# A change to a kernel

A Trainium2 kernel in raw Bass. Each change is traced through the code before it is run; then its result is given, and at the end why.

## The inputs

From the reference program:

~~~python
kernel_name = 'mk_adaln_ffn_d2_seqx_r8_3b3c16'
~~~

The reference program's inputs, by name, type and shape:

~~~text
x: float32 [32, 32, 256]
itok_B_0_7: int32 [32]
L0_cond_weights: float32 [8, 32, 32]
L0_ffn_Wr: float32 [8, 256]
L0_ffn_Wg: float32 [8, 176, 256]
L0_ffn_Wu: float32 [8, 176, 256]
L0_ffn_Wd: float32 [8, 256, 176]
L1_cond_Wg: float32 [256, 1024]
L1_cond_Wu: float32 [256, 1024]
L1_cond_Wd: float32 [1024, 256]
L1_cond_Ag: float32 [8, 256, 16]
L1_cond_Bg: float32 [8, 16, 1024]
L1_cond_Au: float32 [8, 256, 16]
L1_cond_Bu: float32 [8, 16, 1024]
L1_cond_Ad: float32 [8, 1024, 16]
L1_cond_Bd: float32 [8, 16, 256]
L1_ffn_router_w: float32 [16, 256]
L1_ffn_w_gate: float32 [16, 256, 176]
L1_ffn_w_up: float32 [16, 256, 176]
L1_ffn_w_down: float32 [16, 176, 256]
L1_ffn_sh_gate: float32 [256, 704]
L1_ffn_sh_up: float32 [256, 704]
L1_ffn_sh_down: float32 [704, 256]
L1_ffn_sh_gate_w: float32 [256, 1]
~~~

## The kernel

This version passes the check below. Parts that the changes do not touch are left out, as marked.

~~~python
from contextlib import ExitStack
import numpy as np
import concourse.bass as bass
from concourse import mybir
F32 = mybir.dt.float32
F32R = mybir.dt.float32r
BF16 = mybir.dt.bfloat16
I32 = mybir.dt.int32
U32 = mybir.dt.uint32
ALU = mybir.AluOpType
ACT = mybir.ActivationFunctionType
AX_X = mybir.AxisListType.X
P = 128
H = 256
KH = H // P
B, S = 32, 32
N = B * S
NT = N // P
HALF = N // 2
BG = P // S
SUBJ = 8
RANK = 16
I_EXP = 176
GRP = 16
GPE = I_EXP // GRP
E0, K0 = 8, 2
CAP = max(1, int(1.25 * (N * 2 / E0)))
E1, K1 = 16, 4
I_SH = 704
LOGIT1 = E1 + 2
I_COND = 1024
L0, COND, SH = 0, 1, 2
STAGES = (L0, COND, SH)
NC = {L0: E0 * I_EXP // P, COND: I_COND // P, SH: -(-I_SH // P)}
C0 = {st: sum(NC[o] for o in STAGES if o < st) for st in STAGES}
SLOT_TILES = N * K1 // P + E1 - 1
RING = 4
AHEAD = RING + 2
HALF_I = I_EXP // 2
GU_N = 2 * I_EXP
SLOT_COLS = SLOT_TILES + SLOT_TILES % 2
VALUES = 3
ROUTE_N = VALUES * SLOT_COLS
KIN = {st: KH + (st == COND) for st in STAGES}
MOUT = {st: KH + (st == COND) for st in STAGES}
WIDTH = {st: (2 * KIN[st] + MOUT[st]) * P for st in STAGES}
WMAX = max(WIDTH.values())
SH_TAIL = I_SH - (NC[SH] - 1) * P
assert 2 * SH_TAIL == P
SM_A = 0
SM_BD = SM_A + KH * 2 * P
SM_SPLIT = SM_BD + H
SM_R0 = 0
SM_R1 = SM_R0 + KH * E0
R_N = SM_R1 + KH * LOGIT1
WD_CUTS = (0, NT * ROUTE_N // (2 * H), -(-NT * (2 * ROUTE_N + SLOT_COLS) // (2 * H)), E1)
WD_EXPERTS = ((WD_CUTS[2], WD_CUTS[3]), (WD_CUTS[0], WD_CUTS[1]), (WD_CUTS[1], WD_CUTS[2]))
CS_ID, CS_TRI, CS_N = 0, P, 2 * P
CI_IOTA, CI_BLK, CI_AD = 0, E1, E1 + BG
CI_N = CI_AD + 4
CT_LT, CT_THR = 0, E1 * E1
CT_ROW = CT_THR + NT
CT_TILE = CT_ROW + P
CT_TOK = CT_TILE + SLOT_COLS
CT_N = CT_TOK + NT
W1_PIECES = NC[COND]
W1_EXP = E1 // W1_PIECES
SPLIT_EXP = 2
W1_SPLITS = E1 // SPLIT_EXP
def build(nc, d):
    with ExitStack() as ctx:
        def sb(name, shape, dt=F32):
            return ctx.enter_context(nc.sbuf_tensor(name, shape, dt))
        def sem(name):
            return ctx.enter_context(nc.semaphore(name))
        cst = sb("cst", [P, CS_N])
        cst0 = sb("cst0", [P, CI_N])
# ... lines 78 to 81 left out
        cst1 = sb("cst1", [P, CT_N])
        def sb_under(name, shape, dt):
            with nc.sbuf_tensor(name, shape, dt) as store:
                return store
        w1_raw = sb_under("w1_raw", [P, E1 * GU_N], F32)
        w1_lo = sb("w1_lo", [P, E1 * GU_N], F32R)
        w1_gu1 = sb("w1_gu1", [P, E1 * GU_N])
        oh_val_store = sb_under("oh_val_store", [P, 2 * NT * ROUTE_N], F32R)
        w1_dn = sb("w1_dn", [P, E1 * 2 * H])
        def carve(store, sizes):
            at, parts_of = 0, []
            for n in sizes:
                parts_of.append(store[:, at:at + n])
                at += n
            return parts_of
        comb_b0, comb_b1, combT, small = carve(w1_raw, [N, N, N, SM_SPLIT])
        wsel8, wblk, *prod = carve(w1_gu1, [NT * S * SUBJ, NT * P] + [HALF] * 4)
        wsel8 = wsel8.rearrange("p (t d j) -> p t d j", t=NT, d=S)
        wblk = wblk.rearrange("p (t b d) -> p t b d", t=NT, b=BG)
        comb_b = [comb_b0, comb_b1]
        x_tok, la = carve(w1_dn[:, WD_CUTS[2] * 2 * H:], [NT * H, 2 * N])
        _, oh_tile = carve(w1_dn, [2 * NT * ROUTE_N, NT * SLOT_COLS])
        x_tok = x_tok.rearrange("p (t h) -> p t h", t=NT)
        zeros = la
        la = la.rearrange("p (j n) -> p j n", j=2)
# ... lines 107 to 109 left out
        routers = sb("routers", [P, R_N])
        wsub = sb("wsub", [P, SUBJ, S])
        xT = sb("xT", [P, KH, N])
# ... lines 113 to 117 left out
        idx_t = sb("idx_t", [P, NT])
# ... lines 119 to 125 left out
        r_sum = sb("r_sum", [P, NT])
        r_rec = sb("r_rec", [P, NT])
        r_gate = sb("r_gate", [P, NT, E1])
        r_top = sb("r_top", [P, NT, 8])
        r_idx = sb("r_idx", [P, NT, 8], U32)
        r_idf = sb("r_idf", [P, NT, 8])
        r_oh = sb("r_oh", [P, K1, NT, E1])
        r_ohb = sb("r_ohb", [P, K0, NT, E0], BF16)
        r_kept = sb("r_kept", [P, K1, NT, E1])
        comb = sb("comb", [P, NT, E0])
        sg = sb("sg", [P, NT])
        sgT = sb("sgT", [NT, P])
        sg_b = sb("sg_b", [P, N])
        multi = sb("multi", [P, NT, E1], BF16)
        r_cmp = sb("r_cmp", [P, E1, E1])
        r_thr = sb("r_thr", [P, E1, NT])
        tiles = sb("tiles", [P, E1])
        ahead = sb("ahead", [P, E1])
        upto = sb("upto", [P, E1])
        first = sb("first", [P, E1])
# ... lines 146 to 183 left out
        def bank(name):
            return ctx.enter_context(nc.psum_tensor(name, [P, 512], F32))
        Y = [[bank(f"y{m}{s}") for s in range(2)] for m in range(KH)]
        GU = [[bank(f"gu{s}{j}") for j in range(2)] for s in range(2)]
        HA = GU[1]
        logit_ps, rank_ps, combT_ps = GU[1][0], Y[0][1], Y[1]
        ROUTE, turn_ps = GU[1]
        at = np.cumsum([0, NT * LOGIT1, NT * E1, E1, ROUTE_N])
        logit1_ps, rank1_ps, count_ps, slot_ps = (ROUTE[:, a:b] for a, b in zip(at[:-1].tolist(), at[1:].tolist()))
        xgT_ps = [GU[1][1][:, i * H:(i + 1) * H] for i in range(2)]
        gu_ps = [GU[0][i][:, 0:GU_N] for i in range(2)]
        hidT_ps = [GU[1][0][0:HALF_I, i * H:(i + 1) * H] for i in range(2)]
        out_ps = [Y[0][i][:, 0:H] for i in range(2)]
        s_in = {k: sem("in_" + k) for k in ("cst", "idx", "small", "wsub", "xtok0", "xtok1", "xT", "cst0", "cst1", "routers", "idx_t")}
        s_raw = [sem(f"raw_landed{i}") for i in range(2)]
        s_comb = [sem(f"comb_landed{i}") for i in range(2)]
        s_scr = sem("scratch_written")
        s_zero, s_yb = sem("zeros_ready"), sem("y_b_zeroed")
        s_w1, s_w1d = sem("w1_gate_up_landed"), sem("w1_down_landed")
        s_w1h, s_w1l = sem("w1_hi_ready"), sem("w1_lo_ready")
        s_x2t, s_x2c, s_x2 = sem("x2_turned"), sem("x2_in_sbuf"), sem("x2_in_dram")
        s_ohs, s_slot, s_ids = sem("slot_onehots"), sem("slots_done"), sem("ids_ready")
        s_sgp, s_sgt = sem("sg_turned"), sem("sg_turned_sbuf")
# ... lines 207 to 223 left out
        s_hh, s_hl = sem("hid_hi_done"), sem("hid_lo_done")
        s_chain = sem("dve_chain")
        s_soh, s_ws8 = sem("subjects_ready"), sem("half_selected")
        s_blk, s_xc = sem("wblk_ready"), sem("cond0_done")
        s_x1 = sem("x1_ready")
        s_actf, s_acth, s_actl = sem("act_f_ready"), sem("act_hi_ready"), sem("act_lo_ready")
        s_cb16 = sem("consts_ready")
        s_logit, s_lgc, s_rlg, s_exp = sem("logits_done"), sem("logits_read"), sem("shifted_ready"), sem("exp_done")
        s_oh, s_rank = sem("onehot_ready"), sem("rank_done")
        s_cmb, s_cmbT, s_cmbS = sem("comb_ready"), sem("combT_done"), sem("combT_in_sbuf")
        s_la, s_lam, s_lah, s_lal = sem("lora_done"), sem("lora_masked"), sem("lora_hi"), sem("lora_lo")
        s_bd, s_ha = sem("cond_done"), sem("lora_down_done")
        s_own = sem("experts_compared")
        s_gated, s_res = sem("shared_gated"), sem("residual_out")
        block = ctx.enter_context(nc.Block())
        def half(s):
            return slice(s * HALF, (s + 1) * HALF)
        COMB0 = [16 * len({r // I_EXP for r in range(c * P, (c + 1) * P)}) for c in range(2)]
        def pair(st, n, s):
            return GU[s if st == L0 or isinstance(n, int) and n == 2 * C0[COND] + 1 else 0]
        def run_tiles(eng, step):
            body = (SLOT_TILES - RING - AHEAD) // RING
            for i in range(RING):
                step(i, i)
            with eng.Fori(0, body) as r:
                for j in range(RING):
                    step(RING + j + RING * r, j)
            for i in range(RING + RING * body, SLOT_TILES):
                step(i, i % RING)
        def gu_cols(st):
            return slice(0, 2 * KIN[st] * P)
        def split_cols(q):
            return slice(q * SPLIT_EXP * GU_N, (q + 1) * SPLIT_EXP * GU_N)
        def dn_cols(st):
            return slice(2 * KIN[st] * P, WIDTH[st])
        def select_subject(eng, t):
            dim = [P, t.stop - t.start, S, SUBJ]
            return eng.tensor_tensor(wsel8[:, t], wsub[:].rearrange("p s d -> p d s").unsqueeze(1).broadcast_to(dim),
                                     subj_oh[:, t].unsqueeze(2).broadcast_to(dim), ALU.mult)
        def rows(tail):
            return slice(SH_TAIL if tail else 0, P)
        def tile(i):
            return bass.ds(i, 1)
        def isa(i, lo):
            return not isinstance(i, int) or i >= lo
        def below(i, hi):
            return not isinstance(i, int) or i < hi
        def run_chunks(eng, st, first, last, chunk):
            pairs = (last - first) // 2
            if pairs > 1:
                with eng.Fori(0, pairs) as i:
                    for k in range(2):
                        chunk(C0[st] + first + k + 2 * i, (C0[st] + first + k) % 2)
                first += 2 * pairs
            for c in range(first, last):
                chunk(C0[st] + c, (C0[st] + c) % 2)
        def wait_pos(eng, s, v):
            if not isinstance(v, int) or v > 0:
                eng.wait_ge(s, v)
        @block.sync
        def _(sp):
            sp.dma_start(idx_ti[:], d["idx_t"]).then_inc(s_in["idx_t"], 16)
            sp.dma_start(cst0[:], d["cst0"]).then_inc(s_in["cst0"], 16)
            sp.dma_start(wsub[:], d["wsub"]).then_inc(s_in["wsub"], 16)
            sp.dma_start(x_tok[:, 0:NT // 2], d["x_tok"][:, 0:NT // 2]).then_inc(s_in["xtok0"], 16)
            sp.dma_start(x_tok[:, NT // 2:], d["x_tok"][:, NT // 2:]).then_inc(s_in["xtok1"], 16)
            def raw(st, c, par):
                wait_pos(sp, s_w, c - 1)
                sp.dma_start(w_raw[par][:, 0:WIDTH[st]], d["w"][st][bass.ds(c - C0[st], 1)]
                             .rearrange("a p n -> (a p) n")).then_inc(s_raw[par], 16)
            def raw_first(st):
                for c in range(C0[st], C0[st] + 2):
                    raw(st, c, c % 2)
            def combs(st, c, par):
                wait_pos(sp, s_h, 2 * c - 2)
                sp.dma_start(comb_b[par][:],
                             d["scr"][bass.ds((c - C0[st]) * (P // GRP), P // GRP)]
                             .unsqueeze(1).broadcast_to([P // GRP, GRP, N])).then_inc(s_comb[par], 16)
            raw_first(L0)
            sp.dma_start(idx_i[:], d["idx"].broadcast_to([P, B])).then_inc(s_in["idx"], 16)
            sp.dma_start(cst[:], d["cst"]).then_inc(s_in["cst"], 16)
            sp.dma_start(routers[:], d["routers"]).then_inc(s_in["routers"], 16)
            sp.dma_start(small, d["small"]).then_inc(s_in["small"], 16)
            for c in range(2, 4):
                raw(L0, c, c % 2)
            sp.dma_start(xT[:], d["xT"]).then_inc(s_in["xT"], 16)
            sp.wait_ge(s_cmbS, 1)
            for c in range(2):
                for e in range(E0):
                    a, b = (min(max(r - c * P, 0), P) for r in (e * I_EXP, (e + 1) * I_EXP))
                    if a < b:
                        sp.dma_start(comb_b[c][a:b], combT[e:e + 1, :].unsqueeze(1).broadcast_to([1, b - a, N])
                                     ).then_inc(s_comb[c], 16)
            sp.dma_start(d["scr"].rearrange("(e g) n -> e g n", g=GPE),
                         combT[0:E0, :].unsqueeze(1).broadcast_to([E0, GPE, N])).then_inc(s_scr, 16)
            sp.wait_ge(s_scr, 16)
            def l0_chunk(c, par):
                combs(L0, c, par)
                raw(L0, c + 2, par)
            run_chunks(sp, L0, 2, NC[L0] - 2, l0_chunk)
            for c in range(NC[L0] - 2, NC[L0]):
                combs(L0, c, c % 2)
            sp.dma_start(cst1[:], d["cst1"]).then_inc(s_in["cst1"], 16)
            sp.wait_ge(s_zero, 1)
            sp.dma_start(d["y_b"].rearrange("(p t) h -> p (t h)", p=P), zeros).then_inc(s_yb, 16)
            raw_first(COND)
            sp.wait_ge(s_h, 2 * NC[L0])
            def w1_piece(k):
                n = W1_EXP * GU_N
                for j, w in enumerate((w1_raw, w1_gu1)):
                    sp.dma_start(w[:, bass.ds(k * n, n)], d["w1_gu"][:, bass.ds(j * E1 * GU_N + k * n, n)]
                                 ).then_inc(s_w1, 16)
            def cond_chunk(c, par):
                raw(COND, c, par)
                w1_piece(c - C0[COND])
# ... lines 339 to 349 left out
            def w1_dn_piece(k):
                w = slice(*(e * 2 * H for e in WD_EXPERTS[k]))
                sp.dma_start(w1_dn[0:HALF_I, w], d["w1_dn"][:, w]).then_inc(s_w1d, 16)
            w1_dn_piece(0)
            sp.wait_ge(s_sgt, 1)
# ... lines 355 to 372 left out
        def _(pool):
            nc.gpsimd.memset(zeros, 0.0).then_inc(s_zero, 1)
            pool.wait_ge(s_in["wsub"], 16)
            pool.wait_ge(s_soh, 1)
            select_subject(nc.gpsimd, slice(NT // 2, NT)).then_inc(s_ws8, 1)
            def low(st, c, par):
                for rounded, split, w in ((s_whi, s_wg, gu_cols(st)), (s_whd, s_w, dn_cols(st))):
                    pool.wait_ge(rounded, c + 1)
                    nc.gpsimd.tensor_tensor(w_lo[par][:, w], w_raw[par][:, w], w_hi[par][:, w].bitcast(F32),
                                            ALU.subtract).then_inc(split, 1)
            low(L0, 0, 0)
            low(L0, 1, 1)
# ... lines 385 to 391 left out
            def w1_low(q):
                pool.wait_ge(s_w1h, q + 1)
                w = split_cols(q)
                nc.gpsimd.tensor_tensor(w1_lo[:, w], w1_raw[:, w], w1_hi[:, w].bitcast(F32),
                                        ALU.subtract).then_inc(s_w1l, 1)
# ... lines 397 to 401 left out
            def hold(sem_of, v):
                pool.wait_ge(sem_of, v)
                pool.sem_inc(s_held, 1)
            def gather(i, j):
                hold(t_get, i + 1)
                nc.gpsimd.indirect_dma_start(xg[j], None, d["x2"], bass.IndirectOffsetOnAxis(ap=get[j][:], axis=0)
                                             ).then_inc(t_in[j], 16)
# ... lines 409 to 419 left out
            def step(i, j):
                scatter(i, j)
                if below(i, SLOT_TILES - AHEAD):
                    gather(i + AHEAD, (j + AHEAD) % RING)
# ... lines 424 to 434 left out
        def _(act):
            A = nc.scalar
            def round_gate_up(st, c, par):
                act.wait_ge(s_raw[par], 8 * (c - par) + 16)
                wait_pos(act, s_d if st == COND else s_u, 2 * c - 2)
                w = gu_cols(st)
                A.activation(w_hi[par][:, w], w_raw[par][:, w], ACT.Copy).then_inc(s_whi, 1)
            def round_down(st, c, par):
                wait_pos(act, s_d, 2 * c - 2)
                w = dn_cols(st)
                A.activation(w_hi[par][:, w], w_raw[par][:, w], ACT.Copy).then_inc(s_whd, 1)
            def round_weights(st, c, par):
                round_gate_up(st, c, par)
                round_down(st, c, par)
            def silu_of(st, n, s, tail=False):
                act.wait_ge(*((s_u, n + 1) if tail else (s_g, n + 1)))
                wait_pos(act, s_prod, n - 1)
                gate = pair(st, n, s)[s if tail else 0][0:SH_TAIL if tail else P]
                A.activation(silu[s][rows(tail)], gate, ACT.Silu).then_inc(s_silu, 1)
            def hid_high(st, n, s, tail=False):
                if st == L0:
                    act.wait_ge(s_h, n + 1)
                else:
                    act.wait_ge(s_prod, n + 1)
                wait_pos(act, s_d, n - 1)
                A.activation(hid_hi[s][rows(tail)], hid[s][rows(tail)], ACT.Copy).then_inc(s_hh, 1)
            def chunk_of(st, nxt=None):
                def chunk(c, par):
# ... lines 463 to 467 left out
                return chunk
            def units(st, first):
                run_chunks(act, st, first, NC[st] - 1, chunk_of(st))
                c = C0[st] + NC[st] - 1
                chunk_of(st, st + 1)(c, c % 2)
            round_weights(L0, 0, 0)
            round_weights(L0, 1, 1)
            for s in range(2):
                act.wait_ge(s_xc, s + 1)
                for m in range(KH):
                    A.activation(act_f[:, m, half(s)], Y[m][s][:], ACT.Copy).then_inc(s_actf, 1)
            for s in range(2):
                for m in range(KH):
                    act.wait_ge(s_actf, s * KH + m + 1)
                    A.activation(act_hi[:, m, half(s)], act_f[:, m, half(s)], ACT.Copy).then_inc(s_acth, 1)
            act.wait_ge(s_rlg, 1)
            A.activation(r_ex[:, :, 0:E0], r_lg[:, :, 0:E0], ACT.Exp).then_inc(s_exp, 1)
            for n in range(4):
                silu_of(L0, n, n % 2)
                if n == 2:
                    round_gate_up(L0, 2, 0)
            for n in range(4):
                hid_high(L0, n, n % 2)
            round_down(L0, 2, 0)
            units(L0, 2)
            for s in range(2):
                for m in range(KH):
                    act.wait_ge(s_x1, s * KH + m + 1)
                    A.activation(act_hi[:, m, half(s)], xT[:, m, half(s)], ACT.Copy).then_inc(s_acth, 1)
            for s in range(2):
                for j in range(2):
                    act.wait_ge(s_lam, 2 * s + j + 1)
                    A.activation(la_hi[:, j, half(s)], la[:, j, half(s)], ACT.Copy).then_inc(s_lah, 1)
            chunk_of(COND)(C0[COND], C0[COND] % 2)
            units(COND, 1)
            for s in range(2):
                act.wait_ge(s_lam, 4 + s + 1)
                A.activation(la_hi[:, 0, half(s)], la[:, 0, half(s)], ACT.Copy).then_inc(s_lah, 1)
            for s in range(2):
                act.wait_ge(s_bd, s + 1)
                for m in range(KH):
                    A.activation(act_hi[:, m, half(s)], Y[m][s][:], ACT.Copy).then_inc(s_acth, 1)
            for s in range(2):
                for m in range(KH):
                    act.wait_ge(s_actl, 4 * KH + s * KH + m + 1)
                    A.activation(act_f[:, m, half(s)], Y[m][s][:], ACT.Copy).then_inc(s_actf, 1)
            c = C0[SH]
            def turned(b):
                act.wait_ge(s_x2t, b + 1)
                A.activation(x_tok[:, 2 * b:2 * b + 2].rearrange("p t h -> p (t h)"), turn_ps[:],
                             ACT.Copy).then_inc(s_x2c, 1)
            def turned_in(i, par):
                act.wait_ge(t_xT, i + 1)
                if isa(i, 2):
                    act.wait_ge(t_gu, i - 1)
                A.activation(xgT_hi[par][:], xgT_ps[par][:, 0:P], ACT.Copy).then_inc(t_xh, 1)
                A.activation(xgT_1[par][:], xgT_ps[par][:, P:2 * P], ACT.Copy).then_inc(t_xTs, 1)
            def w1_high(q):
                if q == 0:
                    act.wait_ge(s_w1, 16 * KH * W1_PIECES)
                w = split_cols(q)
                A.activation(w1_hi[:, w], w1_raw[:, w], ACT.Copy).then_inc(s_w1h, 1)
            for n in range(2 * NC[SH]):
                s, k = n % 2, c + n // 2
# ... lines 532 to 538 left out
                if n == 0:
                    act.wait_ge(s_rlg, 2)
                    A.activation(r_ex[:], r_lg[:], ACT.Exp).then_inc(s_exp, 1)
                elif n <= 4:
                    turned(n - 1)
                elif n == 5:
                    act.wait_ge(s_sgp, 1)
                    A.activation(sgT[:], turn_ps[0:NT, 0:P], ACT.Copy).then_inc(s_sgt, 1)
                if 1 <= n <= W1_SPLITS:
                    w1_high(n - 1)
            def step(i, j):
                par = j % 2
                act.wait_ge(t_gu, i + 1)
                if isa(i, 2):
                    act.wait_ge(t_hd, i - 1)
                A.activation(t_silu[par], gu_ps[par][:, 0:I_EXP], ACT.Silu).then_inc(t_act, 1)
                if below(i, SLOT_TILES - 1):
                    turned_in(i + 1, 1 - par)
                if isinstance(i, int) and 1 <= i < 3:
                    act.wait_ge(s_bt, i)
                    for b in range(2):
                        t = (i - 1) * NT // 2 + 2 * b
                        A.activation(base[:, t:t + 2].rearrange("p t h -> p (t h)"), Y[b][i - 1][:],
                                     ACT.Copy).then_inc(s_bc, 1)
            run_tiles(act, step)
        @block.vector
        def _(dve):
            count = [0]
            def chain(ins):
                count[0] += 1
                ins.then_inc(s_chain, 1)
                dve.wait_ge(s_chain, count[0])
            V = nc.vector
            blkm = cst0[:, CI_BLK:CI_BLK + BG]
            dve.wait_ge(s_in["idx_t"], 16)
            chain(V.tensor_copy(idx_t[:], idx_ti[:]))
            dve.wait_ge(s_in["cst0"], 16)
            V.tensor_tensor(subj_oh[:], cst0[:, CI_IOTA:CI_IOTA + SUBJ].unsqueeze(1).broadcast_to([P, NT, SUBJ]),
                            idx_t[:].unsqueeze(2).broadcast_to([P, NT, SUBJ]), ALU.is_equal).then_inc(s_soh, 1)
            dve.wait_ge(s_soh, 1)
            dve.wait_ge(s_in["wsub"], 16)
            for q in range(4):
                t = slice(q * NT // 4, (q + 1) * NT // 4)
# ... lines 582 to 586 left out
                dim = [P, NT // 4, BG, S]
                V.tensor_tensor(wblk[:, t], wsel[:, t].unsqueeze(2).broadcast_to(dim),
                                blkm.unsqueeze(1).unsqueeze(3).broadcast_to(dim), ALU.mult).then_inc(s_blk, 1)
            dve.wait_ge(s_in["idx"], 16)
            chain(V.tensor_copy(idx_f[:], idx_i[:]))
            V.tensor_scalar(lmask[:], idx_f[:], cst0[:, CI_AD:CI_AD + 1], None, ALU.is_equal).then_inc(s_cb16, 1)
            dve.wait_ge(s_in["cst"], 16)
            V.tensor_copy(tri[:], cst[:, CS_TRI:CS_TRI + P]).then_inc(s_cb16, 1)
            V.memset(ones[:], 1.0).then_inc(s_cb16, 1)
            def act_low(base, src):
                for s in range(2):
                    for m in range(KH):
                        dve.wait_ge(s_acth, base + s * KH + m + 1)
                        V.tensor_tensor(act_lo[:, m, half(s)], src(m, s), act_hi[:, m, half(s)].bitcast(F32),
                                        ALU.subtract).then_inc(s_actl, 1)
            def shift(lg, ne):
                chain(V.reduce_max(r_max[:], lg, axis=AX_X))
                return V.tensor_tensor(r_lg[:, :, 0:ne], lg, r_max[:].unsqueeze(2).broadcast_to([P, NT, ne]),
                                       ALU.subtract)
            def softmax(ne, j):
                dve.wait_ge(s_exp, j)
                chain(V.reduce_sum(r_sum[:], r_ex[:, :, 0:ne], axis=AX_X))
                chain(V.reciprocal(r_rec[:], r_sum[:]))
                chain(V.tensor_tensor(r_gate[:, :, 0:ne], r_ex[:, :, 0:ne],
                                      r_rec[:].unsqueeze(2).broadcast_to([P, NT, ne]), ALU.mult))
# ... lines 612 to 619 left out
                chain(ins)
                chain(V.tensor_copy(r_idf[:], r_idx[:]))
            def onehot(out, ne, k):
                iota = cst0[:, CI_IOTA:CI_IOTA + ne].unsqueeze(1).broadcast_to([P, NT, ne])
                return V.tensor_tensor(out[:, k, :, 0:ne], iota,
                                       r_idf[:, :, k].unsqueeze(2).broadcast_to([P, NT, ne]), ALU.is_equal)
            def comb_out():
                for s in range(2):
                    dve.wait_ge(s_cmbT, s + 1)
                    ins = V.tensor_copy(combT[0:E0, half(s)], combT_ps[s][0:E0, :])
                ins.then_inc(s_cmbS, 1)
            def product(st, n, s, out, tail=False):
                dve.wait_ge(s_u, n + 1)
                dve.wait_ge(s_silu, n + 1)
                up = pair(st, n, s)[s if tail else 1]
                V.tensor_tensor(out[rows(tail)], silu[s][rows(tail)], up[rows(tail)], ALU.mult).then_inc(s_prod, 1)
            def weigh(st, c, par, s, src):
                dve.wait_ge(s_prod, 2 * c + s + 1)
                dve.wait_ge(s_comb[par], 8 * (c - par) + COMB0[par])
                V.tensor_tensor(hid[s][:], src[:], comb_b[par][:, half(s)], ALU.mult).then_inc(s_h, 1)
            def hid_low(n, s, tail=False):
                dve.wait_ge(s_hh, n + 1)
                wait_pos(dve, s_d, n - 1)
                V.tensor_tensor(hid_lo[s][rows(tail)], hid[s][rows(tail)], hid_hi[s][rows(tail)].bitcast(F32),
                                ALU.subtract).then_inc(s_hl, 1)
            def unit(st, c, par, s, tail=False):
                n = 2 * c + s
                product(st, n, s, prod[s] if st == L0 else hid[s], tail)
                if st == L0:
                    weigh(st, c, par, s, prod[s])
                hid_low(n, s, tail)
            def units(st, first):
                run_chunks(dve, st, first, NC[st], lambda c, par: [unit(st, c, par, s) for s in range(2)])
            act_low(0, lambda m, s: act_f[:, m, half(s)])
            dve.wait_ge(s_logit, 1)
            shift(logit_ps[:, 0:NT * E0].rearrange("p (t e) -> p t e", t=NT), E0).then_inc(s_rlg, 1)
            softmax(E0, 1)
            top(E0)
            onehot(r_ohb, E0, 0)
            onehot(r_ohb, E0, 1).then_inc(s_oh, 1)
            product(L0, 0, 0, prod[0])
            dve.wait_ge(s_oh, 1)
            dve.wait_ge(s_rank, 1)
            rank = rank_ps[:, 0:K0 * NT * E0].rearrange("p (k t e) -> p k t e", k=K0, t=NT)
            for k in range(K0):
                ins = V.scalar_tensor_tensor(out=r_kept[:, k, :, 0:E0], in0=rank[:, k], scalar=float(CAP),
                                             in1=r_ohb[:, k], op0=ALU.is_le, op1=ALU.mult)
            chain(ins)
            for k in range(K0):
                ins = V.tensor_tensor(r_oh[:, k, :, 0:E0], r_kept[:, k, :, 0:E0],
                                      r_top[:, :, k].unsqueeze(2).broadcast_to([P, NT, E0]), ALU.mult)
            chain(ins)
            V.tensor_tensor(comb[:, :, 0:E0], r_oh[:, 0, :, 0:E0], r_oh[:, 1, :, 0:E0], ALU.add).then_inc(s_cmb, 1)
            comb_out()
            product(L0, 1, 1, prod[1])
            product(L0, 2, 0, prod[2])
            for s in range(2):
                weigh(L0, 0, 0, s, prod[s])
            for s in range(2):
                hid_low(s, s)
            product(L0, 3, 1, prod[3])
            dve.wait_ge(s_hl, 2)
            for s in range(2):
                weigh(L0, 1, 1, s, prod[2 + s])
            for s in range(2):
                hid_low(2 + s, s)
            units(L0, 2)
            dve.wait_ge(s_in["xT"], 16)
            for s in range(2):
                dve.wait_ge(s_d, 2 * C0[COND] - 1 + s)
                for m in range(KH):
                    V.tensor_tensor(xT[:, m, half(s)], xT[:, m, half(s)], Y[m][s][:], ALU.add).then_inc(s_x1, 1)
                for m in range(KH):
                    dve.wait_ge(s_acth, 4 + s * KH + m + 1)
                    V.tensor_tensor(act_lo[:, m, half(s)], xT[:, m, half(s)], act_hi[:, m, half(s)].bitcast(F32),
                                    ALU.subtract).then_inc(s_actl, 1)
            dve.wait_ge(s_yb, 16)
            dve.wait_ge(s_cb16, 3)
            def keep_adapter(j, s, ps):
                mask = lmask[:, s * B // 2:(s + 1) * B // 2].unsqueeze(2).broadcast_to([P, B // 2, S])
                V.tensor_tensor(la[:, j, half(s)].rearrange("p (b t) -> p b t", t=S),
                                ps[:].rearrange("p (b t) -> p b t", t=S), mask, ALU.mult).then_inc(s_lam, 1)
            def lora_low(j, s, done):
                dve.wait_ge(s_lah, done)
                V.tensor_tensor(la_lo[:, j, half(s)], la[:, j, half(s)], la_hi[:, j, half(s)].bitcast(F32),
                                ALU.subtract).then_inc(s_lal, 1)
            for s in range(2):
                for j in range(2):
# ... lines 708 to 734 left out
            chain(V.tensor_tensor(r_kept[:, 1], r_oh[:, 2], r_oh[:, 3], ALU.add))
            V.tensor_tensor(multi[:], r_kept[:, 0], r_kept[:, 1], ALU.add).then_inc(s_oh, 1)
            V.tensor_scalar(r_max[:], r_ex[:, :, E1], 1.0, None, ALU.add)
            chain(V.tensor_scalar(r_sum[:], r_sum[:], 1e-9, None, ALU.max))
            V.reciprocal(sg[:], r_max[:]).then_inc(s_cmb, 1)
            chain(V.reciprocal(r_rec[:], r_sum[:]))
            chain(V.tensor_tensor(r_top[:, :, 0:K1], r_top[:, :, 0:K1],
# ... lines 742 to 776 left out
            def slot_rows(k):
                if k >= 2:
                    dve.wait_ge(s_slot, k - 1)
                V.tensor_tensor(oh_row[k % 2], cst1[:, CT_ROW:CT_ROW + P].unsqueeze(1).broadcast_to([P, NT, P]),
                                row_k[:, k].unsqueeze(2).broadcast_to([P, NT, P]), ALU.is_equal)
# ... lines 782 to 800 left out
            def tokens(i, j):
                if isa(i, RING):
                    dve.wait_ge(t_xT, i - RING + 1)
                V.tensor_scalar(get[j][:], get_f[:, tile(i)], 1.0, None, ALU.mult).then_inc(t_get, 1)
# ... lines 805 to 813 left out
            def turned_low(i, par):
                dve.wait_ge(t_xTs, i + 1)
                V.tensor_tensor(xgT_lo[par][:], xgT_ps[par][:, 0:P], xgT_hi[par][:].bitcast(F32),
                                ALU.subtract).then_inc(t_xl, 1)
# ... lines 818 to 825 left out
            def gate_shared(s):
                dve.wait_ge(s_sgb, 16)
                dve.wait_ge(s_d, 2 * (C0[SH] + NC[SH]) - 1 + s)
                for m in range(KH):
                    V.tensor_tensor(gated[s][:, m], Y[m][s][:], sg_b[:, half(s)], ALU.mult).then_inc(s_gated, 1)
            def add_x1(s):
                dve.wait_ge(s_gated, KH * (s + 1))
                for m in range(KH):
                    V.tensor_tensor(xT[:, m, half(s)], xT[:, m, half(s)], gated[s][:, m], ALU.add).then_inc(s_res, 1)
            gate_shared(0)
            def hidden(i, par):
                dve.wait_ge(t_act, i + 1)
                if isa(i, 2):
                    dve.wait_ge(t_hT, i - 1)
                V.tensor_tensor(t_hid[par], t_silu[par], gu_ps[par][:, I_EXP:GU_N], ALU.mult).then_inc(t_hd, 1)
# ... lines 841 to 846 left out
            def turned_hidden(i, par):
                dve.wait_ge(t_hT, SLOT_TILES if not below(i, SLOT_TILES - 2) else i + 1)
                if isa(i, 2):
                    dve.wait_ge(t_dn, i - 1)
                V.tensor_copy(t_hidT[par][:].rearrange("p k n -> p (k n)"), hidT_ps[par]).then_inc(t_hTs, 1)
# ... lines 852 to 871 left out
        def _(pe):
            T = nc.tensor
            def mm3(out, w, x, start, stop):
                T.matmul(out, w[0], x[0], start=start, stop=False)
                T.matmul(out, w[0], x[1], start=False, stop=False)
                return T.matmul(out, w[1], x[0], start=False, stop=stop)
            def parts(t, *ix):
                return tuple(a[ix] for a in t)
            ACTV, SMALL, LA = (act_hi, act_lo), (small_hi, small_lo), (la_hi, la_lo)
            A = slice(None)
            for s in range(2):
                pe.wait_ge(s_in[f"xtok{s}"], 16)
                for t in range(s * NT // 2, (s + 1) * NT // 2):
                    pe.wait_ge(s_blk, t // 2 + 1)
# ... lines 886 to 889 left out
            def logits(ps, done, off, ne):
                pe.wait_ge(s_in["routers"], 16)
                for t in range(NT):
                    if t % 4 == 0:
                        pe.wait_ge(s_actf, done + (t // 4 + 1) * KH)
                    for k in range(KH):
                        last = T.matmul(ps[:, t * ne:(t + 1) * ne], act_f[:, k, t * P:(t + 1) * P],
                                        routers[:, off + k * ne:off + (k + 1) * ne], start=k == 0, stop=k == KH - 1)
                last.then_inc(s_logit, 1)
            eye = cst[:, CS_ID:CS_ID + P]
            def comb_transposed():
                pe.wait_ge(s_cmb, 1)
                for t in range(NT):
                    ins = T.transpose(combT_ps[t // 4][0:E0, (t % 4) * P:(t % 4 + 1) * P], comb[:, t], eye)
                    if t % 4 == 3:
                        ins.then_inc(s_cmbT, 1)
            def ranks():
                pe.wait_ge(s_cb16, 3)
                pe.wait_ge(s_oh, 1)
                oh = r_ohb[:].rearrange("p k t e -> p (k t e)")
                total = K0 * NT * E0
                T.matmul(rank_ps[:, 0:total], tri[:], oh, start=True, stop=False)
                for b in range(1, K0 * NT):
                    last = T.matmul(rank_ps[:, b * E0:total], ones[:], oh[:, 0:total - b * E0], start=False,
                                    stop=b == K0 * NT - 1)
                last.then_inc(s_rank, 1)
            def gate_up(st, c, par, s, lora=False, between=None, tail=False):
                n, K = 2 * c + s, KIN[st]
                back = 2 if st == L0 or tail and s == 1 else 1
                if s == 0:
                    pe.wait_ge(s_wg, c + 1)
                if not (lora and s == 1):
                    wait_pos(pe, s_silu, n + 1 - back)
                    wait_pos(pe, s_prod, n + 1 - back)
                if tail:
                    for k in range(K):
                        last = mm3(GU[0][s][:], parts((w_hi[par], w_lo[par]), A, slice(k * P, (k + 1) * P)),
                                   parts(ACTV, A, k, half(s)), k == 0, k == K - 1)
                    last.then_inc(s_u, 1)
                    return
                for j, done in ((0, s_g), (1, s_u)):
                    if j and between:
                        between()
                    for k in range(K):
                        if k == KH and lora:
                            pe.wait_ge(s_lal, 2 * s + j + 1)
                        x = parts(ACTV, A, k, half(s)) if k < KH else parts(LA, A, j, half(s))
                        off = (j * K + k) * P
                        last = mm3(pair(st, n, s)[j][:], parts((w_hi[par], w_lo[par]), A, slice(off, off + P)),
                                   x, k == 0, k == K - 1)
                    last.then_inc(done, 1)
            def down(st, c, par, s, start=False, stop=False, tail=False):
                n = 2 * c + s
                if s == 0:
                    pe.wait_ge(s_w, c + 1)
                pe.wait_ge(s_hh, n + 1)
                pe.wait_ge(s_hl, n + 1)
                order = (KH, 0, 1) if stop and st == COND else range(MOUT[st])
                for m in order:
                    if start and m == KH:
                        pe.wait_ge(s_prod, 2 * C0[COND] + 2)
                    off = (2 * KIN[st] + m) * P
                    closed = stop and (st != COND or m == KH)
                    last = mm3((Y[m][s] if m < KH else HA[s])[:], parts((w_hi[par], w_lo[par]), rows(tail), slice(off, off + P)),
                               parts((hid_hi[s], hid_lo[s]), rows(tail)), start, closed)
                    if stop and m == KH:
                        last.then_inc(s_ha, 1)
                last.then_inc(s_d, 1)
            def middle(st, c, par, start=False, stop=False):
                gate_up(st, c, par, 0)
                down(st, c - 1, 1 - par, 1, start=start)
                gate_up(st, c, par, 1)
                down(st, c, par, 0, stop=stop)
# ... lines 963 to 972 left out
            logits(logit_ps, 0, SM_R0, E0)
            pe.wait_ge(s_actl, KH)
            gate_up(L0, 0, 0, 0)
            pe.wait_ge(s_actl, 2 * KH)
            pe.wait_ge(s_rlg, 1)
            gate_up(L0, 0, 0, 1, between=ranks)
            comb_transposed()
            gate_up(L0, 1, 1, 0)
            gate_up(L0, 1, 1, 1)
            gate_up(L0, 2, 0, 0)
            pe.wait_ge(s_cmbS, 1)
            for c in range(2):
                for s in range(2):
                    down(L0, c, c, s, start=c == 0)
            gate_up(L0, 2, 0, 1)
            down(L0, 2, 0, 0)
            run_chunks(pe, L0, 3, NC[L0] - 1, lambda c, par: middle(L0, c, par))
            finish(L0)
            pe.wait_ge(s_small, 2)
            for s in range(2):
# ... lines 993 to 1024 left out
            def turn_gate():
                pe.wait_ge(s_cmb, 2)
                pe.wait_ge(s_x2c, 4)
                T.transpose(turn_ps[0:NT, 0:P], sg[:], eye).then_inc(s_sgp, 1)
            def slots(k):
                pe.wait_ge(s_ohs, k + 1)
# ... lines 1031 to 1107 left out
            def expert(i):
                return pe.value_load(own[0:1, tile(i)], min_val=0, max_val=E1 - 1)
# ... lines 1110 to 1147 left out
            def hold(e):
                for reg, v in zip(held, e):
                    pe.reg_mov(reg, v)
            def take():
                return [pe.snap(reg, min_val=0, max_val=E1 - 1) for reg in held]
# ... lines 1153 to 1167 left out
def chunks(gate, up, down):
    k, i = gate.shape
    n = i // P
    def cols(w):
        return w.reshape(k // P, P, n, P).transpose(2, 1, 0, 3).reshape(n, P, k)
    return np.ascontiguousarray(np.concatenate([cols(gate), cols(up), down.reshape(n, P, -1)], axis=2))
def on_partitions(w):
    return w.reshape(KH, P, -1).transpose(1, 0, 2)
def kernel(**inputs):
# ... lines 1177 to 1194 left out
    w1_gu = np.concatenate([a["L1_ffn_w_gate"], a["L1_ffn_w_up"]], axis=2)
    w1_gu = w1_gu.reshape(E1, KH, P, GU_N).transpose(2, 1, 0, 3).reshape(P, -1)
    w1_dn = a["L1_ffn_w_down"].reshape(E1, 2, HALF_I, H).transpose(2, 0, 1, 3).reshape(HALF_I, -1)
    la = np.stack([on_partitions(flat(a["L1_cond_Ag"])), on_partitions(flat(a["L1_cond_Au"]))], axis=2)
    small = np.concatenate([
        la.reshape(P, -1), lo_b(a["L1_cond_Bd"])], axis=1)
    routers = np.concatenate([
        on_partitions(a["L0_ffn_Wr"].T).reshape(P, -1),
        on_partitions(np.concatenate([a["L1_ffn_router_w"].T, a["L1_ffn_sh_gate_w"], np.zeros((H, 1), np.float32)],
                                     axis=1)).reshape(P, -1)], axis=1)
    cst = np.zeros((P, CS_N), np.float32)
    cst[:, CS_ID:CS_ID + P] = np.eye(P)
    cst[:, CS_TRI:CS_TRI + P] = np.triu(np.ones((P, P)))
    cst0 = np.zeros((P, CI_N), np.float32)
    cst0[:, CI_IOTA:CI_IOTA + E1] = np.arange(E1)
    cst0[np.arange(P), CI_BLK + np.arange(P) // S] = 1
    cst0[:, CI_AD] = np.arange(P) // RANK
    cst1 = np.zeros((P, CT_N), np.float32)
    cst1[:, CT_LT:CT_LT + E1 * E1] = np.tril(np.ones((E1, E1)), -1).reshape(-1)
    cst1[:, CT_THR:CT_THR + NT] = P * np.arange(NT)
    cst1[:, CT_ROW:CT_ROW + P] = np.arange(P)
    cst1[:, CT_TILE:CT_TILE + SLOT_COLS] = np.arange(SLOT_COLS)
    cst1[:, CT_TOK:CT_TOK + NT] = np.arange(N).reshape(NT, P).T + 1
    arrays = {
        "cst0": cst0, "cst1": cst1, "w1_gu": w1_gu, "w1_dn": w1_dn, "cst": cst, "idx": a["itok_B_0_7"].reshape(1, B),
        "idx_t": np.repeat(a["itok_B_0_7"].reshape(NT, BG), S, axis=1).T, "small": small, "routers": routers,
        "wsub": np.tile(a["L0_cond_weights"].transpose(1, 0, 2), (BG, 1, 1)),
        "x_tok": x.reshape(NT, P, H).transpose(1, 0, 2), "xT": on_partitions(x.T), "w0": w0, "wc": wc,
        "ws": ws,
    }
    arrays = {k: np.ascontiguousarray(v) for k, v in arrays.items()}
    nc = bacc.Bacc("TRN2", target_bir_lowering=False, num_devices=1)
    d = {k: nc.dram_tensor("in_" + k, v.shape, mybir.dt.from_np(v.dtype), kind="ExternalInput").ap()
         for k, v in arrays.items()}
    d["w"] = {L0: d["w0"], COND: d["wc"], SH: d["ws"]}
    d["scr"] = nc.dram_tensor("scr", (E0 * GPE, N), F32, kind="Internal").ap()
    d["sg"] = nc.dram_tensor("sg_tok", (N,), F32, kind="Internal").ap()
    d["x2"] = nc.dram_tensor("x2", (N, H), F32, kind="Internal").ap()
    d["y_b"] = nc.dram_tensor("y_b", (N, H), F32, kind="Internal").ap()
    d["out"] = nc.dram_tensor("out", (N, H), F32, kind="ExternalOutput").ap()
    build(nc, d)
    r = run(nc, [{"in_" + k: v for k, v in arrays.items()}], core_ids=[0])
    return r.results[0]["out"].reshape(B, S, H)
~~~

## The check

Each version is built for the chip and then run in the instruction-level simulator with its race detector on. The run must end, and the outputs must be finite and agree with the reference within bounds. A version can fail by a data race, a semaphore race, a deadlock, NaN or inf, wrong values, a read of memory that it has not written, or a refusal by the build. The simulator fills memory that was never written with NaN and refuses most reads of bytes that still belong to an earlier tile.

## Change 1, to the kernel above

~~~diff
--- before.py
+++ after.py
@@ -21,8 +21,6 @@
 SUBJ = 8
 RANK = 16
 I_EXP = 176
-GRP = 16
-GPE = I_EXP // GRP
 E0, K0 = 8, 2
 CAP = max(1, int(1.25 * (N * 2 / E0)))
 E1, K1 = 16, 4
@@ -56,6 +54,8 @@
 WD_CUTS = (0, NT * ROUTE_N // (2 * H), -(-NT * (2 * ROUTE_N + SLOT_COLS) // (2 * H)), E1)
 WD_EXPERTS = ((WD_CUTS[2], WD_CUTS[3]), (WD_CUTS[0], WD_CUTS[1]), (WD_CUTS[1], WD_CUTS[2]))
 CS_ID, CS_TRI, CS_N = 0, P, 2 * P
+CB_F, CB_HI, CB_LO, CB_N = 0, E0, 2 * E0, 3 * E0
+SPREAD = 2
 CI_IOTA, CI_BLK, CI_AD = 0, E1, E1 + BG
 CI_N = CI_AD + 4
 CT_LT, CT_THR = 0, E1 * E1
@@ -94,7 +94,8 @@
                 parts_of.append(store[:, at:at + n])
                 at += n
             return parts_of
-        comb_b0, comb_b1, combT, small = carve(w1_raw, [N, N, N, SM_SPLIT])
+        comb_b0, comb_b1, combT, small, sel_raw = carve(w1_raw, [N, N, N, SM_SPLIT, SPREAD * P])
+        _, sel, combT_r = carve(w1_lo, [3 * N + SM_SPLIT + SPREAD * P, SPREAD * P, N])
         wsel8, wblk, *prod = carve(w1_gu1, [NT * S * SUBJ, NT * P] + [HALF] * 4)
         wsel8 = wsel8.rearrange("p (t d j) -> p t d j", t=NT, d=S)
         wblk = wblk.rearrange("p (t b d) -> p t b d", t=NT, b=BG)
@@ -132,7 +133,7 @@
         r_oh = sb("r_oh", [P, K1, NT, E1])
         r_ohb = sb("r_ohb", [P, K0, NT, E0], BF16)
         r_kept = sb("r_kept", [P, K1, NT, E1])
-        comb = sb("comb", [P, NT, E0])
+        comb = sb("comb", [P, NT, CB_N])
         sg = sb("sg", [P, NT])
         sgT = sb("sgT", [NT, P])
         sg_b = sb("sg_b", [P, N])
@@ -194,7 +195,7 @@
         gu_ps = [GU[0][i][:, 0:GU_N] for i in range(2)]
         hidT_ps = [GU[1][0][0:HALF_I, i * H:(i + 1) * H] for i in range(2)]
         out_ps = [Y[0][i][:, 0:H] for i in range(2)]
-        s_in = {k: sem("in_" + k) for k in ("cst", "idx", "small", "wsub", "xtok0", "xtok1", "xT", "cst0", "cst1", "routers", "idx_t")}
+        s_in = {k: sem("in_" + k) for k in ("cst", "idx", "small", "wsub", "xtok0", "xtok1", "xT", "cst0", "cst1", "routers", "idx_t", "sel")}
         s_raw = [sem(f"raw_landed{i}") for i in range(2)]
         s_comb = [sem(f"comb_landed{i}") for i in range(2)]
         s_scr = sem("scratch_written")
@@ -230,7 +231,8 @@
         s_cb16 = sem("consts_ready")
         s_logit, s_lgc, s_rlg, s_exp = sem("logits_done"), sem("logits_read"), sem("shifted_ready"), sem("exp_done")
         s_oh, s_rank = sem("onehot_ready"), sem("rank_done")
-        s_cmb, s_cmbT, s_cmbS = sem("comb_ready"), sem("combT_done"), sem("combT_in_sbuf")
+        s_cmb, s_cmbT, s_cmbS = sem("comb_ready"), sem("combT_done"), sem("combT_split_in_sbuf")
+        s_cmbF, s_sel, s_sprd, s_sprS = sem("combT_in_sbuf"), sem("sel_ready"), sem("comb_spread"), sem("comb_spread_sbuf")
         s_la, s_lam, s_lah, s_lal = sem("lora_done"), sem("lora_masked"), sem("lora_hi"), sem("lora_lo")
         s_bd, s_ha = sem("cond_done"), sem("lora_down_done")
         s_own = sem("experts_compared")
@@ -238,7 +240,10 @@
         block = ctx.enter_context(nc.Block())
         def half(s):
             return slice(s * HALF, (s + 1) * HALF)
-        COMB0 = [16 * len({r // I_EXP for r in range(c * P, (c + 1) * P)}) for c in range(2)]
+        def comb_rows(c):
+            first, last = c * P // I_EXP, ((c + 1) * P - 1) // I_EXP
+            cut = P // 2 if first == last else last * I_EXP - c * P
+            return ((first, 0, cut), (last, cut, P))
         def pair(st, n, s):
             return GU[s if st == L0 or isinstance(n, int) and n == 2 * C0[COND] + 1 else 0]
         def run_tiles(eng, step):
@@ -296,31 +301,26 @@
                     raw(st, c, c % 2)
             def combs(st, c, par):
                 wait_pos(sp, s_h, 2 * c - 2)
-                sp.dma_start(comb_b[par][:],
-                             d["scr"][bass.ds((c - C0[st]) * (P // GRP), P // GRP)]
-                             .unsqueeze(1).broadcast_to([P // GRP, GRP, N])).then_inc(s_comb[par], 16)
+                for e, a, b in comb_rows(c):
+                    sp.dma_start(comb_b[par][a:b], d["scr"][e:e + 1, :].unsqueeze(1).broadcast_to([1, b - a, N])
+                                 ).then_inc(s_comb[par], 16)
             raw_first(L0)
             sp.dma_start(idx_i[:], d["idx"].broadcast_to([P, B])).then_inc(s_in["idx"], 16)
             sp.dma_start(cst[:], d["cst"]).then_inc(s_in["cst"], 16)
             sp.dma_start(routers[:], d["routers"]).then_inc(s_in["routers"], 16)
+            sp.dma_start(sel_raw[0:CB_N], d["sel"]).then_inc(s_in["sel"], 16)
             sp.dma_start(small, d["small"]).then_inc(s_in["small"], 16)
             for c in range(2, 4):
                 raw(L0, c, c % 2)
             sp.dma_start(xT[:], d["xT"]).then_inc(s_in["xT"], 16)
-            sp.wait_ge(s_cmbS, 1)
-            for c in range(2):
-                for e in range(E0):
-                    a, b = (min(max(r - c * P, 0), P) for r in (e * I_EXP, (e + 1) * I_EXP))
-                    if a < b:
-                        sp.dma_start(comb_b[c][a:b], combT[e:e + 1, :].unsqueeze(1).broadcast_to([1, b - a, N])
-                                     ).then_inc(s_comb[c], 16)
-            sp.dma_start(d["scr"].rearrange("(e g) n -> e g n", g=GPE),
-                         combT[0:E0, :].unsqueeze(1).broadcast_to([E0, GPE, N])).then_inc(s_scr, 16)
+            sp.wait_ge(s_cmbF, 2)
+            sp.dma_start(d["scr"], combT[0:E0, :]).then_inc(s_scr, 16)
             sp.wait_ge(s_scr, 16)
             def l0_chunk(c, par):
                 combs(L0, c, par)
                 raw(L0, c + 2, par)
-            run_chunks(sp, L0, 2, NC[L0] - 2, l0_chunk)
+            for c in range(2, NC[L0] - 2):
+                l0_chunk(c, c % 2)
             for c in range(NC[L0] - 2, NC[L0]):
                 combs(L0, c, c % 2)
             sp.dma_start(cst1[:], d["cst1"]).then_inc(s_in["cst1"], 16)
@@ -484,8 +484,16 @@
             A.activation(r_ex[:, :, 0:E0], r_lg[:, :, 0:E0], ACT.Exp).then_inc(s_exp, 1)
             for n in range(4):
                 silu_of(L0, n, n % 2)
+                if n == 1:
+                    for s in range(2):
+                        act.wait_ge(s_cmbS, s + 1)
+                        A.activation(combT[0:E0, half(s)], combT_ps[s][0:E0, :], ACT.Copy).then_inc(s_cmbF, 1)
                 if n == 2:
                     round_gate_up(L0, 2, 0)
+            for c in range(SPREAD):
+                for s in range(2):
+                    act.wait_ge(s_sprd, 2 * c + s + 1)
+                    A.activation(comb_b[c][:, half(s)], Y[c][s][:], ACT.Copy).then_inc(s_sprS, 1)
             for n in range(4):
                 hid_high(L0, n, n % 2)
             round_down(L0, 2, 0)
@@ -593,6 +601,8 @@
             dve.wait_ge(s_in["cst"], 16)
             V.tensor_copy(tri[:], cst[:, CS_TRI:CS_TRI + P]).then_inc(s_cb16, 1)
             V.memset(ones[:], 1.0).then_inc(s_cb16, 1)
+            dve.wait_ge(s_in["sel"], 16)
+            V.tensor_copy(sel[0:CB_N], sel_raw[0:CB_N]).then_inc(s_sel, 1)
             def act_low(base, src):
                 for s in range(2):
                     for m in range(KH):
@@ -626,8 +636,7 @@
             def comb_out():
                 for s in range(2):
                     dve.wait_ge(s_cmbT, s + 1)
-                    ins = V.tensor_copy(combT[0:E0, half(s)], combT_ps[s][0:E0, :])
-                ins.then_inc(s_cmbS, 1)
+                    V.tensor_copy(combT_r[0:CB_N, half(s)], combT_ps[s][0:CB_N, :]).then_inc(s_cmbS, 1)
             def product(st, n, s, out, tail=False):
                 dve.wait_ge(s_u, n + 1)
                 dve.wait_ge(s_silu, n + 1)
@@ -635,7 +644,10 @@
                 V.tensor_tensor(out[rows(tail)], silu[s][rows(tail)], up[rows(tail)], ALU.mult).then_inc(s_prod, 1)
             def weigh(st, c, par, s, src):
                 dve.wait_ge(s_prod, 2 * c + s + 1)
-                dve.wait_ge(s_comb[par], 8 * (c - par) + COMB0[par])
+                if isinstance(c, int) and c < SPREAD:
+                    dve.wait_ge(s_sprS, 2 * c + s + 1)
+                else:
+                    dve.wait_ge(s_comb[par], 16 * (c - par))
                 V.tensor_tensor(hid[s][:], src[:], comb_b[par][:, half(s)], ALU.mult).then_inc(s_h, 1)
             def hid_low(n, s, tail=False):
                 dve.wait_ge(s_hh, n + 1)
@@ -669,15 +681,18 @@
                 ins = V.tensor_tensor(r_oh[:, k, :, 0:E0], r_kept[:, k, :, 0:E0],
                                       r_top[:, :, k].unsqueeze(2).broadcast_to([P, NT, E0]), ALU.mult)
             chain(ins)
-            V.tensor_tensor(comb[:, :, 0:E0], r_oh[:, 0, :, 0:E0], r_oh[:, 1, :, 0:E0], ALU.add).then_inc(s_cmb, 1)
+            f, hi, lo = (comb[:, :, at:at + E0] for at in (CB_F, CB_HI, CB_LO))
+            chain(V.tensor_tensor(f, r_oh[:, 0, :, 0:E0], r_oh[:, 1, :, 0:E0], ALU.add))
+            chain(V.tensor_copy(hi.bitcast(F32R), f))
+            V.tensor_tensor(lo, f, hi, ALU.subtract).then_inc(s_cmb, 1)
             comb_out()
             product(L0, 1, 1, prod[1])
             product(L0, 2, 0, prod[2])
+            product(L0, 3, 1, prod[3])
             for s in range(2):
                 weigh(L0, 0, 0, s, prod[s])
             for s in range(2):
                 hid_low(s, s)
-            product(L0, 3, 1, prod[3])
             dve.wait_ge(s_hl, 2)
             for s in range(2):
                 weigh(L0, 1, 1, s, prod[2 + s])
@@ -900,9 +915,18 @@
             def comb_transposed():
                 pe.wait_ge(s_cmb, 1)
                 for t in range(NT):
-                    ins = T.transpose(combT_ps[t // 4][0:E0, (t % 4) * P:(t % 4 + 1) * P], comb[:, t], eye)
+                    ins = T.transpose(combT_ps[t // 4][0:CB_N, (t % 4) * P:(t % 4 + 1) * P], comb[:, t], eye)
                     if t % 4 == 3:
                         ins.then_inc(s_cmbT, 1)
+            def comb_spread():
+                pe.wait_ge(s_sel, 1)
+                for c in range(SPREAD):
+                    for s in range(2):
+                        pe.wait_ge(s_cmbS, s + 1)
+                        if c == 1:
+                            pe.wait_ge(s_cmbF, s + 1)
+                        T.matmul(Y[c][s][:], sel[0:CB_N, c * P:(c + 1) * P], combT_r[0:CB_N, half(s)], start=True,
+                                 stop=True).then_inc(s_sprd, 1)
             def ranks():
                 pe.wait_ge(s_cb16, 3)
                 pe.wait_ge(s_oh, 1)
@@ -979,8 +1003,9 @@
             comb_transposed()
             gate_up(L0, 1, 1, 0)
             gate_up(L0, 1, 1, 1)
+            comb_spread()
             gate_up(L0, 2, 0, 0)
-            pe.wait_ge(s_cmbS, 1)
+            pe.wait_ge(s_sprS, 2 * SPREAD)
             for c in range(2):
                 for s in range(2):
                     down(L0, c, c, s, start=c == 0)
@@ -1215,8 +1240,11 @@
     cst1[:, CT_ROW:CT_ROW + P] = np.arange(P)
     cst1[:, CT_TILE:CT_TILE + SLOT_COLS] = np.arange(SLOT_COLS)
     cst1[:, CT_TOK:CT_TOK + NT] = np.arange(N).reshape(NT, P).T + 1
+    sel = np.zeros((CB_N, SPREAD * P), np.float32)
+    for r in range(SPREAD * P):
+        sel[[CB_HI + r // I_EXP, CB_LO + r // I_EXP], r] = 1
     arrays = {
-        "cst0": cst0, "cst1": cst1, "w1_gu": w1_gu, "w1_dn": w1_dn, "cst": cst, "idx": a["itok_B_0_7"].reshape(1, B),
+        "sel": sel, "cst0": cst0, "cst1": cst1, "w1_gu": w1_gu, "w1_dn": w1_dn, "cst": cst, "idx": a["itok_B_0_7"].reshape(1, B),
         "idx_t": np.repeat(a["itok_B_0_7"].reshape(NT, BG), S, axis=1).T, "small": small, "routers": routers,
         "wsub": np.tile(a["L0_cond_weights"].transpose(1, 0, 2), (BG, 1, 1)),
         "x_tok": x.reshape(NT, P, H).transpose(1, 0, 2), "xT": on_partitions(x.T), "w0": w0, "wc": wc,
@@ -1227,7 +1255,7 @@
     d = {k: nc.dram_tensor("in_" + k, v.shape, mybir.dt.from_np(v.dtype), kind="ExternalInput").ap()
          for k, v in arrays.items()}
     d["w"] = {L0: d["w0"], COND: d["wc"], SH: d["ws"]}
-    d["scr"] = nc.dram_tensor("scr", (E0 * GPE, N), F32, kind="Internal").ap()
+    d["scr"] = nc.dram_tensor("scr", (E0, N), F32, kind="Internal").ap()
     d["sg"] = nc.dram_tensor("sg_tok", (N,), F32, kind="Internal").ap()
     d["x2"] = nc.dram_tensor("x2", (N, H), F32, kind="Internal").ap()
     d["y_b"] = nc.dram_tensor("y_b", (N, H), F32, kind="Internal").ap()
~~~

### Trace

**1. Hunks in order.**
- GRP and GPE are removed. CB_F, CB_HI, CB_LO, CB_N = 0, 8, 16, 24 and SPREAD = 2 are added.
- `w1_raw` gains `sel_raw`; `w1_lo` gains `sel` and `combT_r`.
- `comb` widens from 8 to 24 columns per token tile.
- Semaphores in_sel, s_cmbF, s_sel, s_sprd and s_sprS are added, and s_cmbS is now counted per half.
- COMB0 gives way to `comb_rows`.
- SP: `combs` issues two DMAs from an (8, N) scratch, a `sel` load is added, the direct comb_b loads for chunks 0 and 1 go, and the loop is unrolled.
- ACT: copies to `combT` and to `comb_b`.
- DVE: rounds `sel`, `comb_out` writes `combT_r`, `weigh` has new waits, comb is split in three, and product 3 moves earlier.
- PE: transposes 24 columns, `comb_spread` is added, and a wait changes before `down`.
- Host: `sel` is built and `scr` is (E0, N).

**2. Placement.** `sb_under` closes its tensor before returning it, so does `w1_lo` lie on `w1_raw`? Both are [P, 5632] four-byte tensors allocated in succession, and `w1_low` subtracts between them in place, so overlap must be assumed. In `w1_raw`: comb_b0 0..1024, comb_b1 1024..2048, combT 2048..3072, small 3072..3840 (SM_SPLIT = 512+256), sel_raw 3840..4096. In `w1_lo`: skip 4096, sel 4096..4352, combT_r 4352..5376. This is disjoint from the raw carve and inside 5632. Lines 107 to 109 are left out, so another view there is not judged. `comb` grows by 8*16*4 = 512 bytes; the SBUF total cannot be formed from the printed lines.

**3. Reuse by layer 1 weights.** `w1_piece` lands in `w1_raw` after `sp.wait_ge(s_h, 2 * NC[L0])`, that is s_h >= 22. The matmuls reading sel and combT_r precede s_sprd, then the ACT copies, then s_sprS, then `weigh`, then s_h. sel_raw is read by an earlier DVE copy on the path to s_h. The combT DMA is awaited by SP itself through `sp.wait_ge(s_scr, 16)`. Every old reader is ahead of the overwrite.

**4. First writes of the new operands.** `sel_raw[0:24]` comes from a (24, 256) DRAM array; DVE waits s_in["sel"] 16. SP reaches that DMA through `raw_first(L0)`, whose waits for c = 0 and 1 have v = -1 and 0 and are skipped, so DVE cannot starve. DVE writes `sel[0:24]` and `combT_r[0:24]` as F32R, which are exactly the rows the matmul reads. Stationary is [24,128], moving is [24,512], output is one 2 KiB fp32 bank. The operands are legal in size and memory.

**5. Splitting comb.** `chain` completes f, then `hi.bitcast(F32R)` is written and chained, then lo = f - hi increments s_cmb. The same-engine read-after-write hazard named in the Trainium skill's VectorE page is covered by those chain waits. PE waits s_cmb 1, so f, hi and lo are all complete. Four transposes fill rows 0..24 and all 512 columns of one combT_ps bank before each s_cmbT.

**6. Values of the spread.** sel has ones at rows 8+r//176 and 16+r//176, so output row r is hi+lo of expert r//176. Row 175 takes expert 0, row 176 expert 1, row 255 expert 1. Rows 0..8 of combT_r are finite and weighted by zero. hi is already rounded and lo is a small remainder, so rounding again costs little. The old loads put expert 0 at rows 0..176 and expert 1 after: the mapping is equal.

**7. PSUM banks.** combT_ps is Y[1]; rank_ps is Y[0][1]. Could the spread overwrite rank? DVE reads rank in the r_kept instructions, chains on them, and only later raises s_cmb; PE passed that before transposing. Y[0][0] was read by ACT into act_f, and `logits` waited s_actf up to 4. For c = 1 PE waits s_cmbS s+1 (DVE has read) and s_cmbF s+1 (ACT has read). ACT starts its own read of Y[1][s] only after s_cmbS s+1, so ACT and DVE never read that bank together. While PE writes Y[1][0], ACT may read Y[1][1], another bank. ACT reads each spread after its s_sprd count, and PE holds `down` at s_sprS 4. The PSUM skill page's collision rule (no two engines on one bank and quadrant at once) is kept.

**8. Progress of the prologue.** Does the new ACT wait close a cycle?
- PE gate_up n=0 and n=1 need no silu or product: n+1-2 is -1 and 0. `ranks` sits inside n=1 and needs s_oh, which DVE raises before product 0.
- ACT silu 0 needs s_g 1 and silu 1 needs s_g 2. It then waits s_cmbS 1 and 2, which need s_cmbT, s_cmb and s_rank; the DVE path also crosses product 0 (s_u 1, s_silu 1). None needs ACT beyond silu 0.
- PE n=2 needs silu 1 and prod 1; n=3 needs silu 2 and prod 2. Product 1 follows comb_out on DVE with s_u 2 and s_silu 2 available.
- PE `comb_spread` needs s_sel, s_cmbS 2 and s_cmbF 2, all raised before silu 2.
- PE n=4 needs s_wg 3, silu 3 and prod 3. ACT gives silu 2, then `round_gate_up(L0, 2, 0)` with s_u >= 2, then silu 3 with s_g 4 and prod 2.
- ACT copies four spreads, s_sprS = 4, then hid_high 0 waits s_h 1.
- DVE product 2 and product 3 need s_u 4 and s_silu 4, with no dependence on hid. Then weigh(0) needs s_sprS 1 and 2, hid_low(0,1) needs s_hh 1 and 2, and weigh(1) needs s_sprS 3 and 4.
- hid_high(2) needs s_d 1: PE's first `down` needs s_hh 1, s_hl 1 and s_w 1, all reachable.
No cycle forms.

**9. The moved product.** Product 3 writes prod[3], a region of its own, and silu[1] is overwritten by silu 3 only after s_prod 2. `unit(4)` writes prod[0] after weigh 0 on DVE. GU[1] stays held until s_prod 4 in gate_up n=5. The move changes when s_prod reaches 4.

**10. Chunk rows.** NC[L0] = 11, so combs run for c = 2..10.
- c=2: rows 256..383, experts 1 and 2, cut 352-256 = 96.
- c=3: 384..511, expert 2 twice, cut 64.
- c=6: 768..895, experts 4 and 5, cut 112.
- c=8: cut 32; c=9: experts 6 and 7, cut 80; c=10: 1280..1407, expert 7 twice, cut 64.
Each covers 0..128 once, with sources inside 0..7. The source pattern, one row broadcast over b-a, has as many elements as the destination.

**11. s_comb counts.** Each chunk adds 32 to its parity. `weigh` waits 16*(c-par): c=2 gives 32, c=3 gives 32, c=6 gives 96 (third even chunk), c=10 gives 160 (fifth). The DMA skill page warns that DMAs sharing one semaphore can fill each other's count. Here the wait is for the full total of both, and chunk c+2 is issued only after s_h >= 2c+2, when both halves of c are weighed. No later increment can meet an earlier wait. Chunks 0 and 1 add nothing to s_comb, matching the removed loads.

**12. comb_b overwrite and scratch.** c=2 overwrites ACT's comb_b0 after s_h 2, and c=3 overwrites comb_b1 after s_h 4. Scratch is written from combT after s_cmbF 2 and read after s_scr 16. Unrolling keeps `raw(L0, c + 2, par)` for c=2..8, that is weights 4..10, with the same s_w waits. `comb_rows` receives only Python ints; the DVE loop still passes an expression, and `isinstance` guards it.

**13. Forecast.** No printed line yields a fault. The riskiest access is the matmul into Y[1][s], the bank that holds the transposed comb read by two engines; `pe.wait_ge(s_cmbF, s + 1)` together with the s_cmbS wait closes it. What remains open is the unseen views of `w1_lo` and the SBUF total. A pass is expected.

Verdict before the run: it passes the check (chance of passing: 86 in 100).

### Result

The version passed the check. It also gave the right result on a Trainium2 chip.

## Why change 1 passed

A near version failed with a data race:

~~~text
PsumBankConflict: PSUM bank conflict (core 0): Activation READ(y10) and the earlier DVE READ(y10) both use PSUM bank 2, partitions 0-31, and nothing orders them: the earlier instruction is DVE instruction #54 and engine Activation is only synchronized with DVE instructions through #53.
Prior Instruction I-1177 : DVE TensorCopy wait:S[combT_done]>=1 out=[dt.float32r@w1_lo_set+4352:[[5632, 24], [1, 512]]] in=[dt.float32@y10_set:[[512, 24], [1, 512]]]  update:S[combT_split_in_sbuf]++1
[cut]
~~~

From that version to this one:

~~~diff
--- before.py
+++ after.py
@@ -487,5 +487,5 @@
                 if n == 1:
                     for s in range(2):
-                        act.wait_ge(s_cmbT, s + 1)
+                        act.wait_ge(s_cmbS, s + 1)
                         A.activation(combT[0:E0, half(s)], combT_ps[s][0:E0, :], ACT.Copy).then_inc(s_cmbF, 1)
                 if n == 2:
~~~

The easiest place to break was the pair of reads of the transposed comb. `comb_out` on DVE copies rows 0 to 23 of `combT_ps[s]` into `combT_r`, and ACT copies rows 0 to 7 of the same bank into `combT`. Both are only reads, and both become ready when PE raises `s_cmbT`. The PSUM skill page gives the rule: two engines in one bank and quadrant at once collide, reads against reads included.

`act.wait_ge(s_cmbS, s + 1)` keeps them apart, because `s_cmbS` is raised by the DVE copy itself on completion.

The near version had `act.wait_ge(s_cmbT, s + 1)` there. That orders ACT after PE's transposes, and through them after DVE's comb writes (likely the message's #53), but not after DVE instruction #54. The message names the pair: Activation READ(y10) against the DVE TensorCopy that waits `combT_done` and updates `combT_split_in_sbuf`, in bank 2, partitions 0-31.

The next writer of that bank, the `c == 1` spread matmul, waits for both readers: `s_cmbS` at `s + 1` and `s_cmbF` at `s + 1`. ACT's added wait closes no cycle, since `comb_out` needs nothing from ACT beyond its first Silu.

The trace in hindsight. The forecast was right. Step 7 decided it: it noted that ACT starts its read of `Y[1][s]` only after `s_cmbS`, so the two readers never share the bank. That is the ordering the near version lacks. Step 13 ranked the later matmul into that bank as the riskiest access.



Step 2 rested on an assumed overlap of `w1_raw` and `w1_lo`, with lines 107 to 109 left out and the SBUF total unformed. The pass settles both doubts for the check, and the message confirms `combT_r` at offset 4352 in rows of 5632. The right result on the chip supports the two-part split of comb that step 6 accepted.

To carry over. When a change gives a PSUM bank and quadrant a second reader on another engine, check that one reader is ordered after the other's completion (here by a wait on its semaphore), not only after the producer's, and that the bank's next writer is ordered after both.
